# A change to a kernel

A Trainium2 kernel in raw Bass. Each change is traced through the code before it is run; then its result is given, and at the end why.

## The inputs

From the reference program:

~~~python
kernel_name = 'mk_decoder_postln_d4_seqx_r4_43de13'
~~~

The reference program's inputs, by name, type and shape:

~~~text
x: float32 [2, 1024, 256]
ctx_1024: float32 [2, 154, 256]
mask_1xSxS2_ff0: float32 [1, 1024, 154]
L0_attn_Wq: float32 [256, 256]
L0_attn_Wk: float32 [256, 256]
L0_attn_Wv: float32 [256, 256]
L0_attn_Wb: float32 [256, 4]
L0_attn_conv_q: float32 [256, 1, 4]
L0_attn_conv_k: float32 [256, 1, 4]
L0_attn_conv_v: float32 [256, 1, 4]
L0_attn_g: float32 [64]
L0_attn_Wo: float32 [256, 256]
L0_xattn_Wq: float32 [256, 256]
L0_xattn_bq: float32 [256]
L0_xattn_Wk: float32 [256, 16]
L0_xattn_bk: float32 [16]
L0_xattn_Wv: float32 [256, 16]
L0_xattn_bv: float32 [16]
L0_xattn_Wo: float32 [256, 256]
L0_xattn_bo: float32 [256]
L0_ffn_index_b: int32 [512]
L0_ffn_index_t: int32 [512]
L0_ffn_sw1: float32 [128, 256]
L0_ffn_sb1: float32 [128]
L0_ffn_sw2: float32 [128, 256]
L0_ffn_sb2: float32 [128]
L0_ffn_sw3: float32 [256, 128]
L0_ffn_sb3: float32 [256]
L0_ffn_s_ln_g: float32 [128]
L0_ffn_s_ln_b: float32 [128]
L0_ffn_sg_w: float32 [1, 256]
L0_ffn_sg_b: float32 [1]
L0_ffn_eg_w: float32 [8, 256]
L0_ffn_eg_b: float32 [8]
L0_ffn_exp_bias: float32 [8]
L0_ffn_ew1: float32 [8, 128, 256]
L0_ffn_eb1: float32 [8, 128]
L0_ffn_ew2: float32 [8, 128, 256]
L0_ffn_eb2: float32 [8, 128]
L0_ffn_ew3: float32 [8, 256, 128]
L0_ffn_eb3: float32 [8, 256]
L0_ffn_sel_ln_g: float32 [128]
L0_ffn_sel_ln_b: float32 [128]
L1_attn_W_dq: float32 [256, 64]
L1_attn_W_uq: float32 [64, 256]
L1_attn_q_ln_g: float32 [64]
L1_attn_q_ln_b: float32 [64]
L1_attn_W_dkv: float32 [256, 64]
L1_attn_W_ukv: float32 [64, 512]
L1_attn_kv_ln_g: float32 [64]
L1_attn_kv_ln_b: float32 [64]
L1_attn_W_o: float32 [256, 256]
L1_xattn_kernel_q: float32 [1, 1, 256, 256]
L1_xattn_kernel_k: float32 [1, 1, 256, 256]
L1_xattn_kernel_v: float32 [1, 1, 256, 256]
L1_xattn_bias_q: float32 [256]
L1_xattn_bias_k: float32 [256]
L1_xattn_bias_v: float32 [256]
L1_ffn_w_gate: float32 [1024, 256]
L1_ffn_w_up: float32 [1024, 256]
L1_ffn_w_down: float32 [256, 1024]
L2_attn_W_qkv: float32 [768, 256]
L2_attn_W_out: float32 [256, 256]
L2_xattn_Wq: float32 [256, 256]
L2_xattn_bq: float32 [256]
L2_xattn_Wk: float32 [256, 256]
L2_xattn_bk: float32 [256]
L2_xattn_Wv: float32 [256, 256]
L2_xattn_bv: float32 [256]
L2_xattn_Wo: float32 [256, 256]
L2_xattn_bo: float32 [256]
L2_ffn_wqkv: float32 [2, 256, 1536]
L2_ffn_q_scale: float32 [2, 64]
L2_ffn_k_scale: float32 [2, 64]
L2_ffn_wo: float32 [2, 512, 256]
L2_ffn_ln_g: float32 [2, 256]
L2_ffn_ln_b: float32 [2, 256]
L2_ffn_w1: float32 [2, 256, 1364]
L2_ffn_b1: float32 [2, 1364]
L2_ffn_w2: float32 [2, 682, 256]
L2_ffn_b2: float32 [2, 256]
L3_attn_W_in: float32 [256, 1024]
L3_attn_conv_w: float32 [512, 1, 4]
L3_attn_conv_b: float32 [512]
L3_attn_W_out: float32 [512, 256]
L3_xattn_Wq: float32 [256, 256]
L3_xattn_bq: float32 [256]
L3_xattn_Wkv: float32 [256, 512]
L3_xattn_bkv: float32 [512]
L3_xattn_Wo: float32 [256, 256]
L3_xattn_bo: float32 [256]
L3_ffn_Wg: float32 [8, 256]
L3_ffn_W1: float32 [8, 256, 1024]
L3_ffn_b1: float32 [8, 1024]
L3_ffn_W2: float32 [8, 1024, 256]
L3_ffn_b2: float32 [8, 256]
~~~

## The kernel

This version passes the check below. Parts that the changes do not touch are left out, as marked.

~~~python
from contextlib import ExitStack, contextmanager
import numpy as np
import concourse.bass as bass
from concourse import mybir
F32 = mybir.dt.float32
BF16 = mybir.dt.bfloat16
I32 = mybir.dt.int32
U32 = mybir.dt.uint32
ALU = mybir.AluOpType
ACT = mybir.ActivationFunctionType
AX = mybir.AxisListType.X
P = 128
B = 2
S = 1024
D = 256
DC = D // P
TOK = B * S
NT = TOK // P
BLK = 512
NB = TOK // BLK
TPB = BLK // P
CTX = 154
LN_EPS = 1e-5
NEG = -1e30
# ... lines 25 to 34 left out
    sems = {n: nc.alloc_semaphore(f"{n}_{nc.next_id()}") for n in names}
# ... lines 36 to 38 left out
def sbuf(es, nc, name, shape, dt=F32):
    return es.enter_context(nc.sbuf_tensor(f"{name}_{nc.next_id()}", shape, dt))
def spread(v, parts=P):
    return v.rearrange("(o n) -> o n", o=1).broadcast_to((parts, v.shape[0]))
def rows(a):
    a = np.asarray(a)
    return np.ascontiguousarray(a.reshape(a.shape[0] // P, P, -1).transpose(1, 0, 2))
# ... lines 46 to 48 left out
    width = [(0, 0)] * a.ndim
    width[axis] = (0, n - a.shape[axis])
# ... lines 51 to 54 left out
        def _(sp):
            sp.dma_start(K.XT[0][:], w["xT"]).then_inc(s["loaded"], 16)
            sp.dma_start(K.ctxT[:], w["ctxT"]).then_inc(s["loaded"], 16)
            sp.dma_start(K.Xtok[:], w["xtok"]).then_inc(s["loaded"], 16)
            sp.wait_ge(s["loaded"], 16 * 3)
# ... lines 60 to 84 left out
def finish(nc, K, wt, src, n_k, bias=None, relu=False):
# ... lines 86 to 134 left out
            def recip(p):
                dve.wait_ge(s["std_done"], p + 1)
                std = st[:, 2 * p:2 * p + 2, 8:9]
                dve.reciprocal(std, std).then_inc(s["recip_done"], 1)
# ... lines 139 to 158 left out
            def copy(t):
                act.wait_ge(s["back_turned"], t + 1)
                act.activation(xo[:, :, t * P:(t + 1) * P], back(t)[:, 0:D].rearrange("p (c k) -> p c k", c=2), ACT.Copy).then_inc(s["copied"], 1)
# ... lines 162 to 169 left out
    K.cur = 1 - K.cur
# ... lines 171 to 254 left out
    K.cur = 1 - K.cur
def project(nc, K, es, n_m, n_k, wt, src, evac_act, evac_dve, n_blk=NB, loads=(), width=lambda j: BLK):
    with phase(nc, K.sems, "loaded done act_out dve_out") as (block, s):
        steps = [(m, j) for m in range(n_m) for j in range(n_blk)]
        @block.sync
        def _(sp):
            for dst, srcd in loads:
                sp.dma_start(dst, srcd).then_inc(s["loaded"], 16)
# ... lines 263 to 297 left out
        def _(act):
            for dst, src in pairs[1::2]:
                act.dma_start(dst, src).then_inc(s["loaded"], 16)
# ... lines 301 to 303 left out
        def _(sp):
            sp.wait_ge(K.late, K.late_count)
def copy_to(dst, bias=None, relu=False):
# ... lines 307 to 309 left out
        return act.activation(dst(m, j), src, ACT.Relu if relu else ACT.Identity, bias=bias(m))
# ... lines 311 to 317 left out
def tile_of_block(xT):
    return lambda k, t: xT[:, k, t * P:(t + 1) * P]
def block_of(xT):
    return lambda k, j: xT[:, k, j * BLK:(j + 1) * BLK]
def ctx_values(nc, K, V, Wv, bias_row, relu, live=True):
# ... lines 323 to 355 left out
        QT = sbuf(es, nc, "QT", [P, DC, TOK])
        KT = sbuf(es, nc, "KT", [P, DC, B * 256])
        V = sbuf(es, nc, "V", [P, B, 2, D])
# ... lines 359 to 378 left out
            def _(act):
                for n in range(2 * NB):
                    act.wait_ge(s["done"], n + 1)
                    j, kt = divmod(n, 2)
                    act.activation(ST[:, kt, j * BLK:(j + 1) * BLK], K.bank[n][:], ACT.Relu, scale=float(D) ** -0.5).then_inc(s["relued"], 1)
# ... lines 384 to 392 left out
HD = D // HEADS
HPC = P // HD
# ... lines 395 to 398 left out
def middle(ap, n):
    return ap.unsqueeze(1).broadcast_to((ap.shape[0], n, ap.shape[1]))
def inner(ap, n):
    return ap.unsqueeze(2).broadcast_to((ap.shape[0], ap.shape[1], n))
def cross_attention(nc, K, w, pre, scale, slopes=None):
    with ExitStack() as es:
        Wo = sbuf(es, nc, "Wo", [P, DC, D])
        bo = sbuf(es, nc, "bo", [P, D])
        OT = sbuf(es, nc, "OT", [P, DC, TOK])
        with ExitStack() as inside:
# ... lines 409 to 412 left out
            with ExitStack() as temp:
                Wq, Wk, Wv = (sbuf(temp, nc, n, [P, DC, D]) for n in ("Wq", "Wk", "Wv"))
                bq, bk, bv = (sbuf(temp, nc, n, [P, DC]) for n in ("bq", "bk", "bv"))
                KT, VT = (sbuf(temp, nc, n, [P, DC, B * 256]) for n in ("KT", "VT"))
# ... lines 417 to 474 left out
                def _(pool):
                    for n in range(steps):
                        pool.wait_ge(s["recip_done"], n + 1)
                        pool.tensor_copy(Rx[:, n % 2, :].rearrange("p (h d) -> p h d", h=HPC), inner(st(n, 2), HD)).then_inc(s["recip_spread"], 1)
# ... lines 479 to 534 left out
                        dve.tensor_scalar(st(n, 0)[:, h0:h1], st(n, 0)[:, h0:h1], -scale, None, ALU.mult).then_inc(s["max_done"], 1)
# ... lines 536 to 624 left out
        K.rel = sbuf(es, nc, "rel", [P, S // P, CTX])
# ... lines 626 to 633 left out
        Wq, Wk, Wv, Wo = (sbuf(es, nc, n, [P, DC, D]) for n in ("Wq", "Wk", "Wv", "Wo"))
        bq, bk = (sbuf(es, nc, n, [P, DC]) for n in ("bq", "bk"))
        bv, bo = (sbuf(es, nc, n, [P, D]) for n in ("bv", "bo"))
        QT, OT = (sbuf(es, nc, n, [P, DC, TOK]) for n in ("QT", "OT"))
        KT = sbuf(es, nc, "KT", [P, DC, B * 256])
        V = sbuf(es, nc, "V", [P, B, 2, D])
# ... lines 640 to 649 left out
        scale = float(D) ** -0.5
        Pr = sbuf(es, nc, "probs", [P, 2, CTX])
        PT = sbuf(es, nc, "probsT", [P, 2, 2, BLK])
# ... lines 653 to 655 left out
            def _(pool):
                pool.memset(PT[:, :, 1, :], 0.0).then_inc(s["zeroed"], 1)
# ... lines 658 to 695 left out
                    dve.tensor_scalar(stat[:, t % 2, 0:1], stat[:, t % 2, 0:1], -scale, None, ALU.mult).then_inc(s["max_done"], 1)
                def output(j):
                    dve.wait_ge(s["pv_done"], j + 1)
                    for h in range(DC):
                        dve.tensor_copy(OT[:, h, j * BLK:(j + 1) * BLK], K.bank[4 + 2 * (j % 2) + h][:]).then_inc(s["out"], 1)
# ... lines 701 to 765 left out
    K.cur = 1 - K.cur
# ... lines 767 to 857 left out
        def _(pool):
            pool.iota(ints[:], pattern=[[1, n]], base=0, channel_multiplier=0).then_inc(s["counted"], 1)
        @block.vector
        def _(dve):
            dve.wait_ge(s["counted"], 1)
            dve.tensor_copy(dst, ints[:])
def L3_ffn(nc, K, w):
    xT = K.XT[K.cur]
# ... lines 866 to 918 left out
            def _(act):
                for k in range(len(groups)):
                    act.wait_ge(s["stats_done"], k + 1)
                    v = st[:, k * GT:(k + 1) * GT]
                    act.activation(v[:, :, 8:9], v[:, :, 1:2], ACT.Sqrt, bias=K.eps[:, 0:1]).then_inc(s["std_done"], 1)
# ... lines 924 to 930 left out
def route_tokens(nc, K, w, xT, x_rows, W1, W2, b1, weights_in, slot, ew, token_at, w_at):
    PAIRS = 2 * NT
    with ExitStack() as es:
# ... lines 934 to 955 left out
        with phase(nc, K.sems, names) as (block, s):
# ... lines 957 to 966 left out
            def _(pool):
                pool.iota(ints[:], pattern=[[1, P]], base=0, channel_multiplier=0).then_inc(s["counted"], 1)
                pool.iota(token_ints[:, 0], pattern=[[1, NT]], base=0, channel_multiplier=0).then_inc(s["counted"], 1)
                pool.iota(token_ints[:, 1], pattern=[[0, NT]], base=0, channel_multiplier=1).then_inc(s["counted"], 1)
# ... lines 971 to 1005 left out
            def _(dve):
# ... lines 1007 to 1053 left out
                past, first = tiles[:, c], tiles[:, 2]
# ... lines 1055 to 1168 left out
                pe.sem_inc(s["turned"], 2)
# ... lines 1170 to 1233 left out
def L1_ffn(nc, K, w):
    xT = K.XT[K.cur]
    n_w = INNER * D
    with ExitStack() as es:
# ... lines 1238 to 1242 left out
        with ExitStack() as inside:
            W = [sbuf(inside, nc, f"W{n}", [P, n_w // P]) for n in "gud"]
# ... lines 1245 to 1250 left out
                def _(sp):
                    for i, n in enumerate(("L1f_Wg", "L1f_Wu", "L1f_Wd")):
                        sp.dma_start(W[i][:], w[n].rearrange("p c n -> p (c n)")).then_inc(s["loaded"], 16)
# ... lines 1254 to 1308 left out
                def _(pool):
                    pool.memset(minus_round[:], -ROUND).then_inc(s["constant"], 1)
# ... lines 1311 to 1386 left out
                dve.sem_inc(s["scaled"], 1)
# ... lines 1388 to 1408 left out
def L2_attn_layout(i):
    W = np.asarray(i["L2_attn_W_qkv"]).T
    return {"L2a_W": rows(W), "L2a_Wo": rows(np.asarray(i["L2_attn_W_out"]).T)}
def L2_attn(nc, K, w):
    xT = K.XT[K.cur]
    NQ = 2 * DC
    with ExitStack() as es:
        Wo = sbuf(es, nc, "Wo", [P, DC, D])
        OT = sbuf(es, nc, "OT", [P, DC, TOK])
        with ExitStack() as inside:
            W = sbuf(inside, nc, "Wqkv", [P, DC, 3 * D])
            QT, KT, RT = (sbuf(inside, nc, n, [P, DC, TOK]) for n in ("QT", "KT", "recip_den"))
            same = sbuf(inside, nc, "same_head", [P, P])
            load(nc, K, (W[:], w["L2a_W"]), later=((Wo[:], w["L2a_Wo"]),))
            with ExitStack() as inn, phase(nc, K.sems, "done min_done exp_done out") as (block, s):
                low = sbuf(inn, nc, "low", [P, 2, BLK])
# ... lines 1425 to 1434 left out
                def _(dve):
                    dve.tensor_copy(same[:].rearrange("p (h d) -> p h d", d=HD), inner(K.head_rows[:], HD))
                    for n in range(len(steps) + 1):
# ... lines 1438 to 1441 left out
                            dve.tensor_scalar(low[:, n % 2, :], K.bank[n % 8][:], 0.0, None, ALU.min).then_inc(s["min_done"], 1)
                        if n > 0:
                            m, j = steps[n - 1]
                            dve.wait_ge(s["exp_done"], n)
                            dst = (QT if m < DC else KT)[:, m % DC, j * BLK:(j + 1) * BLK]
# ... lines 1447 to 1454 left out
                def _(act):
                    for n in range(len(steps)):
                        act.wait_ge(s["min_done"], n + 1)
                        act.activation(low[:, n % 2, :], low[:, n % 2, :], ACT.Exp).then_inc(s["exp_done"], 1)
# ... lines 1459 to 1486 left out
            Qh = sbuf(inside, nc, "Q_heads", [P, 2, HPC, P])
            Vh = sbuf(inside, nc, "V_heads", [P, 2, HPC, P])
# ... lines 1489 to 1491 left out
            with phase(nc, K.sems, "q_spread kv_done kv_out v_spread attn_done attn_out state_out o_done out") as (block, s):
# ... lines 1493 to 1495 left out
                def _(pe):
# ... lines 1497 to 1511 left out
                    for n in range(steps):
# ... lines 1513 to 1518 left out
                        first = t % 8 == 0
# ... lines 1520 to 1529 left out
                def _(act):
                    for n in range(steps):
                        act.wait_ge(s["kv_done"], n + 1)
                        act.activation(kv[:, n % 2, :], K.bank[2][:, 0:2 * P], ACT.Copy).then_inc(s["kv_out"], 1)
# ... lines 1534 to 1539 left out
                        pool.tensor_tensor(Vh[:, n % 2], middle(kv[:, n % 2, 0:P], HPC), K.head_cols[:], ALU.mult).then_inc(s["v_spread"], 1)
                @block.vector
                def _(dve):
# ... lines 1543 to 1546 left out
                        dve.tensor_tensor(Qh[:, n % 2], middle(QT[:, c, t * P:(t + 1) * P], HPC), inner(K.head_rows[:], P), ALU.mult).then_inc(s["q_spread"], 1)
                    def output(n):
                        t, c = divmod(n, DC)
                        dve.wait_ge(s["o_done"], n + 1)
                        dve.tensor_tensor(OT[:, c, t * P:(t + 1) * P], K.bank[3][:, 0:P], RT[:, c, t * P:(t + 1) * P], ALU.mult).then_inc(s["out"], 1)
# ... lines 1552 to 1572 left out
    with phase(nc, K.sems, "step") as (block, s):
# ... lines 1574 to 1582 left out
def feature_ln(nc, K, J, n, halves_, src, dst, g, b):
    with ExitStack() as es, phase(nc, K.sems, "mean_done centred squared var_done std_done normed out") as (block, s):
# ... lines 1585 to 1625 left out
        def _(act):
# ... lines 1627 to 1634 left out
            for j in range(n):
# ... lines 1636 to 1640 left out
                act.activation(std[:, j % 2, :], K.bank[2 + j % 2][:], ACT.Sqrt, bias=K.eps[:, 0:1]).then_inc(s["std_done"], 1)
# ... lines 1642 to 1645 left out
def feature_ln_rows(nc, K, J, n, halves_, src, dst, g, b):
    with ExitStack() as es, phase(nc, K.sems, "prepared mean_done centred squared var_done std_done recip_done spread normed out") as (block, s):
# ... lines 1648 to 1651 left out
        def _(pool):
            pool.memset(std[:], 0.0).then_inc(s["prepared"], 1)
            pool.memset(wide[:], 0.0).then_inc(s["prepared"], 1)
            pool.wait_ge(s["prepared"], 2)
            pool.tensor_copy(wide[:, n - 1:n], J[:, 0:1]).then_inc(s["prepared"], 1)
        @block.tensor
        def _(pe):
# ... lines 1659 to 1675 left out
            pe.wait_ge(s["recip_done"], 1)
            for j in range(n):
                if j >= 4:
                    pe.wait_ge(s["normed"], j - 3)
                pe.matmul(K.bank[4 + j % 4][:], K.ident[:, j:j + 1].broadcast_to((P, P)), std[:], start=True, stop=True).then_inc(s["spread"], 1)
        @block.vector
        def _(dve):
            for j in range(n):
                dve.wait_ge(s["mean_done"], j + 1)
                for h in range(halves_):
                    ins = dve.tensor_tensor(dst(j, h), src(j, h), K.bank[j % 2][:], ALU.subtract)
                ins.then_inc(s["centred"], 1)
            dve.wait_ge(s["std_done"], 1)
            dve.reciprocal(std[0:n, :], std[0:n, :]).then_inc(s["recip_done"], 1)
            for j in range(n):
                dve.wait_ge(s["spread"], j + 1)
                for h in range(halves_):
                    ins = dve.tensor_tensor(dst(j, h), dst(j, h), K.bank[4 + j % 4][:], ALU.mult)
                ins.then_inc(s["normed"], 1)
        @block.scalar
        def _(act):
            for j in range(n):
                act.wait_ge(s["centred"], j + 1)
                if j >= 2:
                    act.wait_ge(s["var_done"], j - 1)
                for h in range(halves_):
                    ins = act.activation(sq[:, j % 2, h, :], dst(j, h), ACT.Square)
                ins.then_inc(s["squared"], 1)
            act.wait_ge(s["var_done"], n)
            act.wait_ge(s["prepared"], 1)
            act.activation(std[0:n, :], K.bank[2][0:n, :], ACT.Sqrt, bias=K.eps[0:n, 0:1]).then_inc(s["std_done"], 1)
            for j in range(n):
                act.wait_ge(s["normed"], j + 1)
                for h in range(halves_):
                    act.activation(dst(j, h), dst(j, h), ACT.Identity, scale=g(j)[:, h:h + 1], bias=b(j)[:, h:h + 1])
LAT = D // 4
def L1_attn_layout(i):
# ... lines 1713 to 1734 stand in the diff
                load(nc, K, (Wd[:], w["L1a_Wd"]),
                     later=((uq[:], w["L1a_uq"]), (ukv[:], w["L1a_ukv"]), (g[:], w["L1a_g"]), (b[:], w["L1a_b"]), (Wo[:], w["L1a_Wo"])))
                block_mean(nc, K, J[:], LAT)
# ... lines 1738 to 1892 stand in the diff
def L0_ffn_layout(i):
    g = lambda n: np.asarray(i["L0_ffn_" + n])
    up = lambda a, sh: np.concatenate([rows(g(a)[e].T) for e in range(L0E)] + [rows(g(sh).T)], axis=2)
    vec = lambda a, sh: np.ascontiguousarray(np.concatenate([g(a), g(sh)[None]]).T)
    ln = lambda a, sh: np.stack([g(a), g(sh)], axis=1)
    return {"L0f_W1": up("ew1", "sw1"), "L0f_W2": up("ew2", "sw2"), "L0f_b1": vec("eb1", "sb1"), "L0f_b2": vec("eb2", "sb2"),
            "L0f_W3": np.concatenate([g("ew3").transpose(2, 0, 1).reshape(P, L0E * D), g("sw3").T], axis=1),
            "L0f_b3": np.concatenate([g("eb3"), g("sb3")[None]]), "L0f_sb3": np.asarray(g("sb3")),
            "L0f_g": ln("sel_ln_g", "s_ln_g"), "L0f_b": ln("sel_ln_b", "s_ln_b"),
            "L0f_Wgate": rows(np.concatenate([g("eg_w"), g("sg_w")]).T), "L0f_bgate": np.concatenate([g("eg_b"), g("sg_b")]),
            "L0f_ebias": g("exp_bias"), "L0f_ib": cols(g("index_b")), "L0f_it": cols(g("index_t")),
            "L0f_ibr": g("index_b"), "L0f_itr": g("index_t")}
def turn_tokens(nc, K):
    xo = K.XT[K.cur]
    with phase(nc, K.sems, "turned act_out dve_out") as (block, s):
        @block.tensor
        def _(pe):
            for t in range(NT):
                if t >= 8:
                    pe.wait_ge(s["act_out"] if t % 2 == 0 else s["dve_out"], (t - 8) // 2 + 1)
                for h in range(DC):
                    ins = pe.transpose(K.bank[t % 8][:, h * P:(h + 1) * P], K.Xtok[:, t, h * P:(h + 1) * P], K.ident[:])
                ins.then_inc(s["turned"], 1)
        @block.scalar
        def _(act):
            for t in range(0, NT, 2):
                act.wait_ge(s["turned"], t + 1)
                act.activation(xo[:, :, t * P:(t + 1) * P], K.bank[t % 8][:, 0:D].rearrange("p (c k) -> p c k", c=2), ACT.Copy).then_inc(s["act_out"], 1)
        @block.vector
        def _(dve):
            for t in range(1, NT, 2):
                dve.wait_ge(s["turned"], t + 1)
                dve.tensor_copy(xo[:, :, t * P:(t + 1) * P], K.bank[t % 8][:, 0:D].rearrange("p (c k) -> p c k", c=2)).then_inc(s["dve_out"], 1)
def L0_ffn(nc, K, w):
    xT = K.XT[K.cur]
# ... lines 1928 to 1930 left out
    with ExitStack() as es:
# ... lines 1932 to 1941 left out
        with ExitStack() as inn:
# ... lines 1943 to 1948 left out
            J = sbuf(inn, nc, "J", [P, P])
# ... lines 1950 to 1953 left out
            with ExitStack() as ix, phase(nc, K.sems, "loaded rows_out counted index_done picked turned out") as (block, s):
# ... lines 1955 to 1966 left out
                def _(sp):
                    sp.dma_start(pool_of_rows[0:TOK].rearrange("(t p) d -> p t d", p=P), K.Xtok[:]).then_inc(s["rows_out"], 16)
                    sp.dma_start(ints[:, 0], w["L0f_ib"]).then_inc(s["loaded"], 16)
                    sp.dma_start(ints[:, 1], w["L0f_it"]).then_inc(s["loaded"], 16)
                    sp.dma_start(intr[:, 0], spread(w["L0f_ibr"])).then_inc(s["loaded"], 16)
                    sp.dma_start(intr[:, 1], spread(w["L0f_itr"])).then_inc(s["loaded"], 16)
# ... lines 1973 to 2012 left out
                def _(act):
                    for q in range(PT4):
                        act.wait_ge(s["turned"], q + 1)
                        act.activation(XmT[:, :, q * P:(q + 1) * P], K.bank[q][:, 0:D].rearrange("p (c k) -> p c k", c=2), ACT.Copy).then_inc(s["out"], 1)
# ... lines 2017 to 2046 left out
            with ExitStack() as gt, phase(nc, K.sems, "scored biased sigma_done ready weights_done") as (block, s):
                sc = sbuf(gt, nc, "scores", [P, PT4, L0E + 1])
# ... lines 2049 to 2112 left out
            def _(act):
                act.wait_ge(s["turned"], 1)
                act.activation(gT[:], K.bank[0][0:L0E + 1, :], ACT.Copy).then_inc(s["turned_out"], 1)
                act.wait_ge(s["stats_done"], 1)
                act.activation(st[:, :, 8:9], st[:, :, 1:2], ACT.Sqrt, bias=K.eps[:, 0:1]).then_inc(s["std_done"], 1)
# ... lines 2118 to 2142 left out
            def _(sp):
                sp.wait_ge(s["added"], PT4 * (L0E + 1) + 1)
                sp.dma_start(pool_of_rows[TOK:TOK + PICKED].rearrange("(q p) d -> p q d", p=P), acc[:]).then_inc(s["stored"], 16)
                sp.wait_ge(s["stored"], 16)
# ... lines 2147 to 2149 left out
            def _(sp):
                sp.dma_start(pool_of_rows[0:TOK].rearrange("(t p) d -> p t d", p=P), K.Xtok[:]).then_inc(s["stored"], 16)
# ... lines 2152 to 2161 left out
NCH = TOK // CH
# ... lines 2163 to 2167 left out
def L0_attn(nc, K, w):
    xT = K.XT[K.cur]
    with ExitStack() as es:
        Wo = sbuf(es, nc, "Wo", [P, DC, D])
        OT = sbuf(es, nc, "OT", [P, DC, TOK])
        g4 = sbuf(es, nc, "g", [P, D])
        with ExitStack() as q_life:
            QK = sbuf(q_life, nc, "q_k_tokens", [P, NT, 2 * D])
            KV = sbuf(q_life, nc, "beta_k_v", [P, NT, 2 * D])
            beta = sbuf(q_life, nc, "beta", [P, NT, L0H])
            LEVELS = 6
            masks = sbuf(q_life, nc, "masks", [P, LEVELS + 1, P])
            with ExitStack() as inn:
                W = sbuf(inn, nc, "W", [P, DC, 3 * D])
# ... lines 2182 to 2191 left out
                with phase(nc, K.sems, names) as (block, s):
# ... lines 2193 to 2195 left out
                    def _(pool):
# ... lines 2197 to 2199 left out
                        for lv in range(LEVELS + 1):
# ... lines 2201 to 2204 left out
                            first, second = (0, 1) if lv < LEVELS else (1, 0)
# ... lines 2206 to 2238 left out
                    def _(act):
                        def take(m):
                            x, c, b = runs[m // 2]
                            t0 = b * (S // P) + (m % 2) * TPB
                            act.wait_ge(s["turned"], m + 1)
                            dst = (QK, QK, KV)[x]
# ... lines 2245 to 2278 left out
                with phase(nc, K.sems, "done") as (block, s):
# ... lines 2280 to 2286 left out
                    def _(act):
                        act.wait_ge(s["done"], 1)
                        act.activation(beta[:], K.bank[0][:, 0:NT * L0H].rearrange("p (t h) -> p t h", h=L0H), ACT.Sigmoid)
                with ExitStack() as nn, phase(nc, K.sems, "squared summed root recip") as (block, s):
                    heads = lambda v: v.rearrange("p (h d) -> p h d", h=L0H)
# ... lines 2292 to 2309 left out
                        dve.sem_inc(s["recip"], 1)
# ... lines 2311 to 2326 left out
            with ExitStack() as inn:
# ... lines 2328 to 2330 left out
                M, MT, X = (sbuf(inn, nc, n, [P, 2, GT, P]) for n in ("M", "M_T", "X"))
# ... lines 2332 to 2413 left out
            sums = sbuf(q_life, nc, "chunk_sums", [P, 2 * DC, NCH])
# ... lines 2415 to 2428 left out
                    pool.tensor_copy(wide[:, NCH - 2:NCH], pick[:]).then_inc(s["step"], 1)
# ... lines 2430 to 2448 left out
                def _(act):
                    for t in range(NT):
                        act.wait_ge(s["wu_done"], t + 1)
                        act.activation(KV[:, t, :], K.bank[t % 2][:], ACT.Copy).then_inc(s["wu_out"], 1)
# ... lines 2453 to 2532 left out
                        dve.scalar_tensor_tensor(out=O[:, t, :], in0=b_, scalar=dot[:, t:t + 1], in1=a, op0=ALU.mult, op1=ALU.add).then_inc(s["o_done"], 1)
# ... lines 2534 to 2542 left out
                        dve.tensor_tensor(v, v, inner(ms[:, t, :], D // L0H), ALU.mult).then_inc(s["scaled"], 1)
                @block.gpsimd
                def _(pool):
                    for t in range(NT):
                        pool.wait_ge(s["scaled"], t + 1)
                        pool.tensor_tensor(O[:, t, :], O[:, t, :], g4[:], ALU.mult).then_inc(s["o_normed"], 1)
# ... lines 2549 to 2562 left out
LH, LHD = 8, 64
LM = LH * LHD // P
HIDP = 6 * P
L2HID = 682
WINDOW = 128
def xpos_tables():
# ... lines 2569 to 2576 left out
    scale = np.power(base[None, :], power[:, None], dtype=f)
    scale = np.concatenate([scale, scale], axis=1)
# ... lines 2579 to 2582 left out
def L2_ffn_layout(i):
# ... lines 2584 to 2586 left out
    for l in range(L2D):
        two = lambda a, axis: np.concatenate([pad(a[..., :L2HID], axis, HIDP), pad(a[..., L2HID:], axis, HIDP)], axis=axis)
# ... lines 2589 to 2598 left out
        def _(act):
            act.activation(sh[:, 0, 1:], v[:, 0], ACT.Copy)
        @block.vector
        def _(dve):
            dve.tensor_copy(sh[:, 1, 1:], v[:, 1])
def local_qkv(nc, K, tile_of, W, tab, QT, KT, V):
    NTB = S // P
    N = 2 * NTB
# ... lines 2607 to 2611 left out
        heads = lambda v: v.rearrange("p (h d) -> p h d", h=LH)
# ... lines 2613 to 2689 left out
def local_attention(nc, K, b, QT, KT, V, half, window_mask, OT):
    NTB = S // P
    QK_SCALE = 8.0
    with ExitStack() as es, phase(nc, K.sems, "q_spread scored max_done exp_done recip_done normed turned pt_out_even pt_out_odd pv_done out") as (block, s):
        Qh = sbuf(es, nc, "Q_heads", [P, 2, LM, 2, P])
        Pr = sbuf(es, nc, "probs", [P, 2, LH, 2 * P])
        PT = sbuf(es, nc, "probsT", [P, LM, 4 * P])
        stat = sbuf(es, nc, "stat", [P, 2, 3, LH])
        keys = lambda t: slice(0 if t else P, 2 * P)
        pt_out = (s["pt_out_even"], s["pt_out_odd"])
# ... lines 2700 to 2745 left out
            def spread(t):
                if t >= 2:
                    dve.wait_ge(s["scored"], LM * (t - 1))
                for hh in range(2):
                    dve.tensor_scalar(Qh[:, t % 2, :, hh, :], QT[:, :, t * P:(t + 1) * P], half[:, hh:hh + 1], None, ALU.mult).then_inc(s["q_spread"], 1)
# ... lines 2751 to 2773 left out
                    dve.tensor_scalar(mx, mx, -QK_SCALE, None, ALU.mult).then_inc(s["max_done"], 1)
# ... lines 2775 to 2824 left out
        steps = [(h, j) for j in range(NB) for h in range(DC)]
        @block.tensor
        def _(pe):
            for n, (h, j) in enumerate(steps):
                for k in range(n_k):
                    ins = pe.matmul(K.bank[n][:], wt(k, h), src(k, j), start=(k == 0), stop=(k == n_k - 1))
                ins.then_inc(s["done"], 1)
# ... lines 2832 to 2840 left out
def L2_ffn(nc, K, w):
    x0, x1 = K.XT[K.cur], K.XT[1 - K.cur]
    with ExitStack() as es:
# ... lines 2844 to 2846 left out
        J = sbuf(es, nc, "J", [P, P])
# ... lines 2848 to 2850 left out
        with phase(nc, K.sems, "step") as (block, s):
# ... lines 2852 to 2862 left out
        for l in range(L2D):
            X = x0 if l == 0 else x1
# ... lines 2865 to 2875 left out
                    with phase(nc, K.sems, "step") as (block, s):
                        @block.vector
                        def _(dve):
                            for i in range(4):
                                dve.tensor_tensor(tab[:, i], tab[:, i], middle(sc[:, i, :], S // P), ALU.mult)
# ... lines 2881 to 2932 left out
                    with phase(nc, K.sems, "step") as (block, s):
                        @block.vector
                        def _(dve):
                            dve.tensor_tensor(x1[:, 0, :], x1[:, 0, :], x0[:, 0, :], ALU.add)
                        @block.gpsimd
                        def _(pool):
                            pool.tensor_tensor(x1[:, 1, :], x1[:, 1, :], x0[:, 1, :], ALU.add)
                    finish_features(nc, K, lambda k, h, j: W2[:, k, h * P:(h + 1) * P], block_of(GT), HIDP // P, b2, x1)
def program(nc, w, out, first=0, last=12):
    with ExitStack() as es:
        K = Fixed()
        K.sems, K.cur = [], 0
        K.out, K.stored = out, nc.alloc_semaphore("stored")
        K.late, K.late_count = nc.alloc_semaphore("late_weights"), 0
        K.XT = [sbuf(es, nc, f"XT{i}", [P, DC, TOK])[:] for i in range(2)]
        K.Xtok = sbuf(es, nc, "Xtok", [P, NT, D])
        K.ctxT = sbuf(es, nc, "ctxT", [P, DC, B, 256])
        K.ones = sbuf(es, nc, "ones", [P, 8 * P])
        K.ident = sbuf(es, nc, "ident", [P, P])
        K.identb = sbuf(es, nc, "identb", [P, P], BF16)
        K.causal_T = sbuf(es, nc, "causal_T", [P, P])
        K.head_cols = sbuf(es, nc, "head_cols", [P, 8, P])
        K.head_rows = sbuf(es, nc, "head_rows", [P, 8])
        K.above = sbuf(es, nc, "above", [P, P], BF16)
        K.below = sbuf(es, nc, "below", [P, P], BF16)
        K.live_keys = sbuf(es, nc, "live_keys", [P, 1])
        K.eps = sbuf(es, nc, "eps", [P, 1])
        K.psum = es.enter_context(nc.psum_tensor("psum", [P, 8, BLK], F32))
        K.bank = [K.psum[:, i, :] for i in range(8)]
# ... lines 2962 to 2967 left out
                def _(sp):
                    sp.dma_start(out.rearrange("b (t p) d -> p (b t) d", p=P), K.Xtok[:]).then_inc(K.stored, 16)
                    sp.wait_ge(K.stored, 16)
# ... lines 2971 to 2994 left out
~~~

## The check

Each version is built for the chip and then run in the instruction-level simulator with its race detector on. The run must end, and the outputs must be finite and agree with the reference within bounds. A version can fail by a data race, a semaphore race, a deadlock, NaN or inf, wrong values, a read of memory that it has not written, or a refusal by the build. The simulator fills memory that was never written with NaN and refuses most reads of bytes that still belong to an earlier tile.

## Change 1, to the kernel above

~~~diff
--- before.py
+++ after.py
@@ -1713,22 +1713,77 @@
     g = lambda n: np.asarray(i["L1_attn_" + n])
     uq = pad(g("W_uq"), 0, P)
     ukv = np.concatenate([np.zeros((LAT, 2 * D), np.float32), g("W_ukv")])
-    return {"L1a_Wd": rows(np.concatenate([g("W_dq"), g("W_dkv")], axis=1)), "L1a_uq": uq, "L1a_ukv": ukv,
+    turned = np.roll(np.arange(D).reshape(DC, P), HALF_TURN, axis=1).ravel()
+    return {"L1a_Wd": rows(np.concatenate([g("W_dq"), g("W_dkv")], axis=1)), "L1a_uq": np.concatenate([uq, uq[:, turned]], axis=1),
+            "L1a_ukv": np.concatenate([ukv, ukv[:, 0:D][:, turned]], axis=1),
             "L1a_g": np.concatenate([g("q_ln_g"), g("kv_ln_g")]).reshape(P, 1), "L1a_b": np.concatenate([g("q_ln_b"), g("kv_ln_b")]).reshape(P, 1),
             "L1a_Wo": rows(g("W_o").T)}
+HALF_TURN = P // 2
+HEAD_ORDER = (0, 2, 4, 6, 1, 3, 5, 7)
+QUAD = 4
+def L1_attn_projections(nc, K, cT, uq, ukv, sign, Q, Qt, KT, V):
+    c_block = lambda j: cT[:, j * BLK:(j + 1) * BLK]
+    jobs = []
+    for c in range(DC):
+        for j in range(NB):
+            cols = slice(j * BLK, (j + 1) * BLK)
+            jobs.append(("Q", uq[:, c * P:(c + 1) * P], c_block(j), [Q[:, par, c, cols] for par in range(2)]))
+            if j % 2 == 1:
+                jobs.append(("Q", uq[:, D + c * P:D + (c + 1) * P], c_block(j), [Qt[:, par, c, j // 2, :] for par in range(2)]))
+            k0 = 2 * D if j % 2 == 1 else 0
+            jobs.append(("K", ukv[:, k0 + c * P:k0 + (c + 1) * P], c_block(j), [KT[:, c, cols]]))
+    for t in range(NT):
+        jobs.append(("V", cT[:, t * P:(t + 1) * P], ukv[:, D:2 * D], [V[:, par, :, t, :] for par in range(2)]))
+    with phase(nc, K.sems, "zeroed done act_out dve_out") as (block, s):
+        @block.gpsimd
+        def _(pool):
+            for par in range(2):
+                pool.memset(V[:, par].rearrange("p c t k -> p (c t k)"), 0.0).then_inc(s["zeroed"], 1)
+        @block.tensor
+        def _(pe):
+            for n, (kind, lhsT, rhs, dsts) in enumerate(jobs):
+                if n >= 8:
+                    pe.wait_ge(s["act_out"] if n % 2 == 0 else s["dve_out"], (n - 8) // 2 + 1)
+                width = D if kind == "V" else BLK
+                pe.matmul(K.bank[n % 8][:, 0:width], lhsT, rhs, start=True, stop=True).then_inc(s["done"], 1)
+        def evacuate(eng, n, copy, scaled, out):
+            kind, _, _, dsts = jobs[n]
+            eng.wait_ge(s["done"], n + 1)
+            for par, dst in enumerate(dsts):
+                if kind == "Q":
+                    ins = scaled(dst, K.bank[n % 8][:], sign[:, par:par + 1])
+                elif kind == "K":
+                    ins = copy(dst, K.bank[n % 8][:])
+                else:
+                    eng.wait_ge(s["zeroed"], 2)
+                    heads = lambda ap: ap.rearrange("p c (g two d) -> p c g two d", two=2, d=HD)[:, :, :, par, :]
+                    ins = copy(heads(dst), heads(K.bank[n % 8][:, 0:D].rearrange("p (c k) -> p c k", c=DC)))
+            ins.then_inc(out, 1)
+        @block.scalar
+        def _(act):
+            for n in range(0, len(jobs), 2):
+                evacuate(act, n, lambda d, x: act.activation(d, x, ACT.Copy), lambda d, x, m: act.activation(d, x, ACT.Copy, scale=m), s["act_out"])
+        @block.vector
+        def _(dve):
+            for n in range(1, len(jobs), 2):
+                evacuate(dve, n, lambda d, x: dve.tensor_copy(d, x), lambda d, x, m: dve.tensor_scalar(d, x, m, None, ALU.mult), s["dve_out"])
 def L1_attn(nc, K, w):
     xT = K.XT[K.cur]
     QT_ = S // P
+    OT = K.XT[1 - K.cur]
     with ExitStack() as es:
         Wo = sbuf(es, nc, "Wo", [P, DC, D])
-        OT = sbuf(es, nc, "OT", [P, DC * TOK])
         with ExitStack() as inside:
-            QT, KT = (sbuf(inside, nc, n, [P, DC * TOK]) for n in ("QT", "KT"))
-            V = sbuf(inside, nc, "V", [P, DC, NT, P])
+            Q = sbuf(inside, nc, "Q", [P, 2, DC, TOK])
+            Qt = sbuf(inside, nc, "Q_turned", [P, 2, DC, B, BLK])
+            V = sbuf(inside, nc, "V", [P, 2, DC, NT, P])
+            masked = sbuf(inside, nc, "masked", [P, P], BF16)
+            sign = sbuf(inside, nc, "sign", [P, 2])
+            scale = float(HD) ** -0.5
             with ExitStack() as inn:
                 Wd = sbuf(inn, nc, "Wd", [P, DC, P])
-                uq = sbuf(inn, nc, "uq", [P, D])
-                ukv = sbuf(inn, nc, "ukv", [P, 2 * D])
+                uq = sbuf(inn, nc, "uq", [P, 2 * D])
+                ukv = sbuf(inn, nc, "ukv", [P, 3 * D])
                 g, b = (sbuf(inn, nc, n, [P, 1]) for n in ("g", "b"))
                 cT = sbuf(inn, nc, "latents", [P, TOK])
                 J = sbuf(inn, nc, "J", [P, P])
@@ -1738,155 +1793,150 @@
                 cb = lambda j: cT[:, j * BLK:(j + 1) * BLK]
                 project(nc, K, inn, 1, DC, lambda k, m: Wd[:, k, :], block_of(xT), *copy_to(lambda m, j: cb(j)))
                 arrive(nc, K)
-                feature_ln(nc, K, J[:], NB, 1, lambda j, h: cb(j), lambda j, h: cb(j), lambda j: g[:], lambda j: b[:])
-                for dst, W in ((QT, uq), (KT, ukv)):
-                    project(nc, K, inn, DC, 1, lambda k, m: W[:, m * P:(m + 1) * P], lambda k, j: cb(j),
-                            *copy_to(lambda m, j: dst[:, m * TOK + j * BLK:m * TOK + (j + 1) * BLK]))
-                with phase(nc, K.sems, "done out") as (block, s):
-                    @block.tensor
-                    def _(pe):
-                        for t in range(NT):
-                            if t >= 8:
-                                pe.wait_ge(s["out"], t - 7)
-                            pe.matmul(K.bank[t % 8][:, 0:D], cT[:, t * P:(t + 1) * P], ukv[:, D:2 * D], start=True, stop=True).then_inc(s["done"], 1)
+                with phase(nc, K.sems, "step") as (block, s):
                     @block.vector
                     def _(dve):
-                        for t in range(NT):
-                            dve.wait_ge(s["done"], t + 1)
-                            dve.tensor_copy(V[:, :, t, :], K.bank[t % 8][:, 0:D].rearrange("p (c k) -> p c k", c=DC)).then_inc(s["out"], 1)
-            Vh = sbuf(inside, nc, "V_heads", [P, QT_, HPC, P])
-            Qh = sbuf(inside, nc, "Q_heads", [P, 2, HPC, P])
-            Sc = sbuf(inside, nc, "scores", [P, 2, S])
-            zero = sbuf(inside, nc, "zero_marks", [P, S])
-            PT = sbuf(inside, nc, "probsT", [P, 2, S])
-            mx = sbuf(inside, nc, "max", [P, 2])
+                        dve.tensor_scalar(masked[:], K.above[:], -1.0, None, ALU.mult)
+                        dve.tensor_reduce(sign[:], K.head_rows[:].rearrange("p (g two) -> p two g", two=2), AX, ALU.add)
+                        dve.drain()
+                        dve.tensor_scalar(sign[:], sign[:], -scale, None, ALU.mult)
+                feature_ln(nc, K, J[:], NB, 1, lambda j, h: cb(j), lambda j, h: cb(j), lambda j: g[:], lambda j: b[:])
+                KT = xT
+                L1_attn_projections(nc, K, cT, uq, ukv, sign, Q, Qt, KT, V)
+            ROT, SLOTS = 3, 6
+            Sc = sbuf(inside, nc, "scores", [P, ROT, S])
+            zero = sbuf(inside, nc, "zero_marks", [P, 2, S])
+            PT = sbuf(inside, nc, "probsT", [P, SLOTS, S])
+            low = sbuf(inside, nc, "min", [P, ROT])
             sums = sbuf(inside, nc, "sums", [P, 2, HPC])
-            rec = sbuf(inside, nc, "recip", [P, HPC])
+            rec = sbuf(inside, nc, "recip", [P, 2, HPC])
             Rx, RT = (sbuf(inside, nc, n, [P, 2, P]) for n in ("recip_spread", "recipT"))
-            scale = float(HD) ** -0.5
-            N = QT_ * HPC
-            names = "q_spread scored max_done exp_done turned pt_out v_spread r_spread pv_done o_done rt_out out"
+            units = [(c, b, q) for c in range(DC) for b in range(B) for q in range(QT_)]
+            steps = [(u, h) for u in range(len(units)) for h in HEAD_ORDER]
+            N, U = len(steps), len(units)
+            keys_of = lambda i: (units[steps[i][0]][2] + 1) * P
+            names = "scored min_done exp_done turned pt_out pv_done recip_done r_spread r_turned rt_out out"
             with phase(nc, K.sems, names) as (block, s):
                 sc = lambda i: K.psum[:, 2 * (i % 2):2 * (i % 2) + 2, :].rearrange("p b k -> p (b k)")
-                ob = lambda q: K.bank[6 + q % 2]
-                def slot_free(eng, sem, u, per, i):
-                    if i >= 2:
-                        eng.wait_ge(sem, u * per + i - 1)
-                def turn_over(eng, u, *pairs):
-                    for sem, per in pairs:
-                        eng.wait_ge(sem, u * per + per)
+                turned = K.psum[:, 4:6, :].rearrange("p b k -> p (b k)")
+                ob = lambda u: K.bank[6 + u % 2]
                 @block.gpsimd
                 def _(pool):
-                    with pool.Fori(0, DC * B) as u:
-                        for kt in range(QT_):
-                            src = V[:].rearrange("p c t k -> p (c t k)")[:, bass.ds(u * (QT_ * P) + kt * P, P)]
-                            pool.tensor_tensor(Vh[:, kt], middle(src, HPC), K.head_cols[:], ALU.mult).then_inc(s["v_spread"], 1)
-                        turn_over(pool, u, (s["pv_done"], N))
+                    for u in range(U):
+                        pool.wait_ge(s["recip_done"], u + 1)
+                        if u >= 2:
+                            pool.wait_ge(s["r_turned"], u - 1)
+                        pool.tensor_copy(Rx[:, u % 2, :].rearrange("p (h d) -> p h d", h=HPC), inner(rec[:, u % 2, :], HD)).then_inc(s["r_spread"], 1)
                 @block.tensor
                 def _(pe):
-                    with pe.Fori(0, DC * B) as u:
-                        def score(i):
-                            q, h = divmod(i, HPC)
-                            if h == 0:
-                                pe.wait_ge(s["q_spread"], u * QT_ + q + 1)
-                            slot_free(pe, s["max_done"], u, N, i)
-                            n = (q + 1) * P
-                            for o in range(0, n, BLK):
-                                e = min(n, o + BLK)
-                                pe.matmul(sc(i)[:, o:e], Qh[:, q % 2, h, :], KT[:, bass.ds(u * S + o, e - o)], start=True, stop=(e < n),
-                                          skip_group_check=True)
-                            pe.matmul(sc(i)[:, n - P:n], K.identb[:], K.above[:], start=False, stop=True, skip_group_check=True).then_inc(s["scored"], 1)
-                        def values(i):
-                            q, h = divmod(i, HPC)
-                            pe.wait_ge(s["pt_out"], u * N + i + 1)
-                            if h == 0:
-                                pe.wait_ge(s["v_spread"], u * QT_ + q + 1)
-                                slot_free(pe, s["out"], u, QT_, q)
-                            for kt in range(q + 1):
-                                ins = pe.matmul(ob(q)[:, 0:P], Vh[:, kt, h, :], PT[:, i % 2, kt * P:(kt + 1) * P], start=(h == 0 and kt == 0),
-                                                stop=(h == HPC - 1 and kt == q))
-                            ins.then_inc(s["pv_done"], 1)
-                            if h == HPC - 1:
-                                pe.wait_ge(s["r_spread"], u * QT_ + q + 1)
-                                pe.transpose(ob(q)[:, P:2 * P], Rx[:, q % 2, :], K.ident[:]).then_inc(s["o_done"], 1)
-                        score(0)
-                        for i in range(N):
-                            if i + 1 < N:
-                                score(i + 1)
-                            pe.wait_ge(s["exp_done"], u * N + i + 1)
-                            if i > 0:
-                                pe.wait_ge(s["pt_out"], u * N + i)
-                            for kt in range(i // HPC + 1):
-                                ins = pe.transpose(K.bank[4 + kt // 4][:, (kt % 4) * P:(kt % 4 + 1) * P], Sc[:, i % 2, kt * P:(kt + 1) * P], K.ident[:])
-                            ins.then_inc(s["turned"], 1)
-                            if i > 0:
-                                values(i - 1)
-                        values(N - 1)
-                        turn_over(pe, u, (s["max_done"], N), (s["out"], QT_))
+                    def score(i):
+                        u, h = steps[i]
+                        c, b, q = units[u]
+                        g, par, n = h // 2, h % 2, keys_of(i)
+                        here = slice(32 * g, 32 * g + 32)
+                        there = slice(32 * ((g + 2) % 4), 32 * ((g + 2) % 4) + 32)
+                        t0 = b * S + q * P
+                        if i >= 2:
+                            pe.wait_ge(s["min_done"], i - 1)
+                        first = min(n, BLK)
+                        pe.matmul(sc(i)[:, 0:first], Q[here, par, c, t0:t0 + P], KT[here, c, b * S:b * S + first],
+                                  start=True, stop=(n > BLK), skip_group_check=True)
+                        if n > BLK:
+                            pe.matmul(sc(i)[:, BLK:n], Qt[there, par, c, b, (q - TPB) * P:(q - TPB + 1) * P], KT[there, c, b * S + BLK:b * S + n],
+                                      start=True, stop=False, skip_group_check=True)
+                        pe.matmul(sc(i)[:, n - P:n], K.identb[:], masked[:], start=False, stop=True, skip_group_check=True).then_inc(s["scored"], 1)
+                    def turn(i):
+                        pe.wait_ge(s["exp_done"], i + 1)
+                        if i >= 1:
+                            pe.wait_ge(s["pt_out"], i)
+                        for kt in range(keys_of(i) // P):
+                            ins = pe.transpose(turned[:, kt * P:(kt + 1) * P], Sc[:, i % ROT, kt * P:(kt + 1) * P], K.ident[:])
+                        ins.then_inc(s["turned"], 1)
+                    def values(quad):
+                        i0 = quad * QUAD
+                        u = steps[i0][0]
+                        c, b, q = units[u]
+                        pe.wait_ge(s["pt_out"], i0 + QUAD)
+                        first, last = steps[i0][1] == HEAD_ORDER[0], steps[i0 + QUAD - 1][1] == HEAD_ORDER[-1]
+                        if first and u >= 2:
+                            pe.wait_ge(s["out"], u - 1)
+                        for kt in range(q + 1):
+                            for i in range(i0, i0 + QUAD):
+                                h = steps[i][1]
+                                g = slice(32 * (h // 2), 32 * (h // 2) + 32)
+                                ins = pe.matmul(ob(u)[g, 0:P], V[:, h % 2, c, b * QT_ + kt, g], PT[:, i % SLOTS, kt * P:(kt + 1) * P],
+                                                start=(first and kt == 0), stop=(last and kt == q), skip_group_check=True)
+                        ins.then_inc(s["pv_done"], 1)
+                        if last:
+                            pe.wait_ge(s["r_spread"], u + 1)
+                            pe.transpose(ob(u)[:, P:2 * P], Rx[:, u % 2, :], K.ident[:]).then_inc(s["r_turned"], 1)
+                    score(0)
+                    score(1)
+                    for i in range(N):
+                        turn(i)
+                        if i + 2 < N:
+                            score(i + 2)
+                        if i % QUAD == 0 and i > 0:
+                            values(i // QUAD - 1)
+                    values(N // QUAD - 1)
                 @block.vector
                 def _(dve):
-                    with dve.Fori(0, DC * B) as u:
-                        def spread(q):
-                            if q >= 2:
-                                dve.wait_ge(s["scored"], u * N + (q - 1) * HPC)
-                            dve.tensor_tensor(Qh[:, q % 2], middle(QT[:, bass.ds(u * S + q * P, P)], HPC), inner(K.head_rows[:], P), ALU.mult).then_inc(s["q_spread"], 1)
-                        def output(q):
-                            dve.wait_ge(s["rt_out"], u * QT_ + q + 1)
-                            dve.tensor_tensor(OT[:, bass.ds(u * S + q * P, P)], ob(q)[:, 0:P], RT[:, q % 2, :], ALU.mult).then_inc(s["out"], 1)
-                        def recip(q):
-                            dve.wait_ge(s["exp_done"], u * N + (q + 1) * HPC)
-                            slot_free(dve, s["o_done"], u, QT_, q)
-                            dve.reciprocal(rec[:], sums[:, q % 2, :])
-                            dve.drain()
-                            dve.tensor_copy(Rx[:, q % 2, :].rearrange("p (h d) -> p h d", h=HPC), inner(rec[:], HD)).then_inc(s["r_spread"], 1)
-                        spread(0)
-                        for i in range(N):
-                            q, h = divmod(i, HPC)
-                            n = (q + 1) * P
-                            if h == 2 and q + 1 < QT_:
-                                spread(q + 1)
-                            slot_free(dve, s["turned"], u, N, i)
-                            dve.wait_ge(s["scored"], u * N + i + 1)
-                            dve.tensor_scalar(zero[:, 0:n], sc(i)[:, 0:n], 0.0, NEG, ALU.is_equal, ALU.mult)
-                            dve.drain()
-                            dve.tensor_tensor_reduce(Sc[:, i % 2, 0:n], sc(i)[:, 0:n], zero[:, 0:n], 1.0, NEG, ALU.add, ALU.max, mx[:, i % 2:i % 2 + 1])
-                            dve.drain()
-                            dve.tensor_scalar(mx[:, i % 2:i % 2 + 1], mx[:, i % 2:i % 2 + 1], -scale, None, ALU.mult).then_inc(s["max_done"], 1)
-                            if q > 0 and h == 0:
-                                recip(q - 1)
-                            if q > 0 and h == 2:
-                                output(q - 1)
-                        recip(QT_ - 1)
-                        output(QT_ - 1)
-                        turn_over(dve, u, (s["turned"], N), (s["o_done"], QT_))
+                    def recip(u):
+                        dve.wait_ge(s["exp_done"], (u + 1) * HPC)
+                        if u >= 2:
+                            dve.wait_ge(s["r_spread"], u - 1)
+                        dve.reciprocal(rec[:, u % 2, :], sums[:, u % 2, :]).then_inc(s["recip_done"], 1)
+                    def output(u):
+                        c, b, q = units[u]
+                        dve.wait_ge(s["rt_out"], u + 1)
+                        t0 = b * S + q * P
+                        dve.tensor_tensor(OT[:, c, t0:t0 + P], ob(u)[:, 0:P], RT[:, u % 2, :], ALU.mult).then_inc(s["out"], 1)
+                    for i in range(N):
+                        u, pos = divmod(i, HPC)
+                        n = keys_of(i)
+                        dve.wait_ge(s["scored"], i + 1)
+                        if i >= ROT:
+                            dve.wait_ge(s["turned"], i - ROT + 1)
+                        if i >= 2:
+                            dve.wait_ge(s["min_done"], i - 1)
+                        dve.tensor_scalar(zero[:, i % 2, 0:n], sc(i)[:, 0:n], 0.0, -NEG, ALU.is_equal, ALU.mult)
+                        dve.drain()
+                        dve.tensor_tensor_reduce(Sc[:, i % ROT, 0:n], sc(i)[:, 0:n], zero[:, i % 2, 0:n], 1.0, -NEG, ALU.add, ALU.min,
+                                                 low[:, i % ROT:i % ROT + 1]).then_inc(s["min_done"], 1)
+                        if u > 0 and pos == 1:
+                            recip(u - 1)
+                        if u > 0 and pos == 4:
+                            output(u - 1)
+                    recip(U - 1)
+                    output(U - 1)
                 @block.scalar
                 def _(act):
-                    with act.Fori(0, DC * B) as u:
-                        def exp(i):
-                            q, h = divmod(i, HPC)
-                            act.wait_ge(s["max_done"], u * N + i + 1)
-                            if h == 0:
-                                slot_free(act, s["r_spread"], u, QT_, q)
-                            p = Sc[:, i % 2, 0:(q + 1) * P]
-                            act.activation(p, p, ACT.Exp, bias=mx[:, i % 2:i % 2 + 1], scale=scale, accum_out=sums[:, q % 2, h:h + 1]).then_inc(s["exp_done"], 1)
-                        def turn_recip(q):
-                            act.wait_ge(s["o_done"], u * QT_ + q + 1)
-                            act.activation(RT[:, q % 2, :], ob(q)[:, P:2 * P], ACT.Copy).then_inc(s["rt_out"], 1)
-                        exp(0)
-                        for i in range(N):
-                            q, h = divmod(i, HPC)
-                            n = (q + 1) * P
-                            act.wait_ge(s["turned"], u * N + i + 1)
-                            slot_free(act, s["pv_done"], u, N, i)
-                            act.activation(PT[:, i % 2, 0:n], K.psum[:, 4:6, :].rearrange("p b k -> p (b k)")[:, 0:n], ACT.Copy).then_inc(s["pt_out"], 1)
-                            if i + 1 < N:
-                                exp(i + 1)
-                            if q > 0 and h == 0:
-                                turn_recip(q - 1)
-                        turn_recip(QT_ - 1)
-                        turn_over(act, u, (s["r_spread"], QT_), (s["pv_done"], N))
-        OTv = OT[:].rearrange("p (c t) -> p c t", c=DC)
-        finish(nc, K, lambda k, t: Wo[:, k, :], tile_of_block(OTv), DC)
+                    def exp(i):
+                        u, h = steps[i]
+                        act.wait_ge(s["min_done"], i + 1)
+                        if i % HPC == 0 and u >= 2:
+                            act.wait_ge(s["recip_done"], u - 1)
+                        p = Sc[:, i % ROT, 0:keys_of(i)]
+                        act.activation(p, p, ACT.Exp, bias=low[:, i % ROT:i % ROT + 1], scale=-1.0, accum_out=sums[:, u % 2, h:h + 1]).then_inc(s["exp_done"], 1)
+                    def turn_recip(u):
+                        act.wait_ge(s["r_turned"], u + 1)
+                        if u >= 2:
+                            act.wait_ge(s["out"], u - 1)
+                        act.activation(RT[:, u % 2, :], ob(u)[:, P:2 * P], ACT.Copy).then_inc(s["rt_out"], 1)
+                    exp(0)
+                    for i in range(N):
+                        u, pos = divmod(i, HPC)
+                        n = keys_of(i)
+                        if i + 1 < N:
+                            exp(i + 1)
+                        act.wait_ge(s["turned"], i + 1)
+                        if i >= SLOTS:
+                            act.wait_ge(s["pv_done"], (i - SLOTS) // QUAD + 1)
+                        act.activation(PT[:, i % SLOTS, 0:n], turned[:, 0:n], ACT.Copy).then_inc(s["pt_out"], 1)
+                        if u > 0 and pos == 1:
+                            turn_recip(u - 1)
+                    turn_recip(U - 1)
+        finish(nc, K, lambda k, t: Wo[:, k, :], tile_of_block(OT), DC)
 L0E = 8
 PICKED = 512
 PT4 = PICKED // P
~~~

### Trace

1. Diff inventory.
- `L1_attn_layout`: `L1a_uq` becomes 2D wide and `L1a_ukv` 3D wide, with rolled column copies.
- `L1_attn_projections`: new. Touches Q, Qt, KT, V, banks 0-7, and semaphores zeroed, done, act_out, dve_out.
- `L1_attn` head: OT becomes `K.XT[1 - K.cur]`. Q, Qt, V double by parity; `masked` and `sign` are new.
- Preparation: one vector phase makes `masked` and `sign`. KT becomes `xT`.
- Attention: four Foris become unrolled loops. Sc has 3 slots, PT 6, zero 2. Scores use banks 0-3, turned 4-5, ob 6-7, with eleven semaphores.
- `finish` reads OT inside XT.

2. Is the roll right? D/HEADS heads with HPC = 8 (`head_rows` is [P, 8]) give HD = 16. `np.roll(..., 64)` puts original row p-64 at p, so group g of 32 rows lands in group (g+2)%4, which is `there`. A roll of 64 rows is four heads, so parity stays and the same `sign` column serves Qt. K turned columns start at 2D in `np.concatenate([ukv, ...])`, matching `k0 = 2 * D`. V is still D:2D.

3. Which halves are turned? KT is turned for j = 1, 3, the second 512 keys of each batch. Qt exists for j = 1, 3 at index j//2 = b. Score uses Q with keys 0:first (unturned), and Qt only when n > 512, so q >= 4 and `(q - TPB)` runs 0 to 3. All indices are in range.

4. `sign`: the sum over g of `head_rows[:, 2g+par]` is 1 on rows of that parity. A `dve.drain()` precedes the in-place multiply by -0.25. The two multiplies and the reduce each write new bytes, and the phase ends before the projections read them. `masked` is -above, so masked keys become large positive. Then `ALU.min` with start 1e30 gives low = min(-s), and `exp(-x + low)` with `scale=-1.0` equals exp(s - max). The zero mark is +1e30, whose exponential is 0. The factor 0.25 is exact, so equality with zero is unchanged. Signs agree.

5. Projection jobs: per c, 4 Q + 2 turned + 4 K = 10, hence 20, plus 16 V = 36. Job 8 waits act_out 1 (job 0), job 9 waits dve_out 1, and job 35 waits dve_out (27//2)+1 = 14, the fourteenth odd job, 27. That is the right owner of bank 3. Scalar and vector engines evacuate different banks. V columns are copied after `zeroed` reaches 2, both memsets, and one par fills only its own 16-column groups. The pointer scale on `ACT.Copy` is an operand the instruction takes; whether the builder objects to it with Copy, the Trainium skill does not say.

6. KT over xT: the last printed reader of xT is the `project` phase, already ended. Does `finish` need it? Its body is mostly left out. The printed copy writes `xo[:, :, t*P:(t+1)*P]` after `back_turned` t+1. If xo is the other XT, it is OT itself. Tile t of OT is read by tile t's matmuls, from which that copy descends, and the other tiles are disjoint. The residual source is not printed.

7. Score operands: a 32-partition lhsT and rhs share a start partition of 0, 32, 64 or 96. The TensorE page of the Trainium skill allows those row tiles. Could two row tiles meet in one bank? With q = 5, head 0: rows 0-31 go to bank 2(i%2), rows 64-95 to the next bank. The mask matmul takes all 128 rows, so it overlaps either tile's rows and cannot run beside it. The next score uses the other bank pair. No meeting there; score(i+2) comes back to this pair with other rows, but only after `min_done` i+1, which follows score(i)'s matmuls.

8. Accumulation bits. For n <= 512 the one start covers the bank and the mask adds. For n > 512 each bank has its own start, and the mask's columns n-128:n lie in the second. In `values`, the first quad has heads 0, 2, 4, 6, hence quadrants 0-3, each with start at kt = 0. The PSUM page of the Trainium skill makes the cleared region bank × quadrant written, so the four starts do not disturb each other. The second quad, heads 1, 3, 5, 7, adds; its V has zeros in the even head's columns, so both heads come out right. The reciprocal transpose clears bits only after the unit's last matmul, and unit u+2 starts anew. Column tiles may share a bank on disjoint partitions.

9. Slots on scores: score(i) waits min_done i-1, so vector step i-2 has read the banks. turn(i) waits pt_out i, so banks 4-5 are free. Vector step i = 3 waits turned 1, so Sc and low slot 0 are past exp(0) and turn(0). Zero slot i%2 waits min_done i-1, the reduce of i-2.

10. PT: copy i = 6 waits pv_done 1 (quad 0 holds 0-3); i = 9 also 1, for index 3; i = 10 waits 2, for index 4. i = 255 waits 63, quad 62, issued at PE i = 252. The count is incremented by the last matmul of the quad, and matmuls complete in program order.

11. Does unit 0's end hang? PE at i = 8 does turn(8), score(10) (min_done 9), then values(1), pt_out 8, then r_spread 1. Vector step 9 needs scored 10 (from PE i = 7), turned 7 and min_done 8, all met; then recip(0) needs exp_done 8, met. GpSimd spreads and PE goes on. Scalar i = 9: exp(10) needs min_done 11, whose step 10 needs turned 8 and scored 11, both met. turned 10 comes after values(1); then `turn_recip(0)`. Vector output(0) at i = 12 finds rt_out 1. No cycle.

12. Reuse at a middle unit, u = 2: exp(16) waits recip_done 1, freeing sums slot 0. recip(2) waits r_spread 1, GpSimd waits r_turned 1, `turn_recip(2)` waits out 1, and values(4) at PE i = 20 waits out 1, posted at step 12. All owners match. End: N = 256, the loop issues quads 0-62, and the tail issues 63. recip(31) needs exp_done 256, then r_spread 32, r_turned 32, rt_out 32, and output(31) closes.

13. ob banks: scalar reads after r_turned, vector after rt_out, so no two engines share the bank. The vector reduce has one PSUM input, `sc(i)`, and zero in SBUF; GpSimd touches only rec and Rx.

14. Space per partition: Q 32, Qt 16, V 32, Sc 12, zero 8, PT 24, spreads about 2, Wo 2, and fixed printed buffers about 62 KiB. That is near 190 KiB against about 208. During projections the small weights and 8 KiB of latents replace Sc, zero and PT. It fits, barring unseen fixed tensors.

15. Weighing: no printed line fails. The riskiest new access is OT living in the buffer that `finish` probably writes; the tile-wise `back_turned` wait closes it as far as shown. Residual risk lies in the hidden body of `finish` and in the builder's view of the Copy scale and partition slices. The forecast is a pass.

Verdict before the run: it passes the check (chance of passing: 79 in 100).

### Result

The version passed the check. It also gave the right result on a Trainium2 chip.

## Why change 1 passed

A near version failed with a data race:

~~~text
RaceCondition: Single-core race (core 0)
WRITE(zero_marks_7858) without proper synchronization with prior op READ(zero_marks_7858) which is DVE instruction #1115, but this WRITE is only synchronized with DVE instructions through #1114.
Prior Instruction I-11847 : DVE TENSOR_TENSOR_REDUCE_ADD_MIN out=[dt.float32@scores_7857_set:[[3072, 128], [1, 128]], dt.float32@min_7860_set:[[3, 128], [1, 1]]] in=[dt.float32@psum_set:[[4096, 128], [1, 128]], dt.float32@zero_marks_7858_set:[[1024, 128], [1, 128]], 1000000000000000000000000000000, 1] isa_opcode=174 verify=True op_name=TENSOR_TENSOR_REDUCE_ADD_MIN rd1_en=True subdim=0 shape=CustomDveShape.TTSS imm2=0.0 row=2 perf_max=0 stateful=False 
[cut]
~~~

From that version to this one:

~~~diff
--- before.py
+++ after.py
@@ -1806,5 +1806,5 @@
             ROT, SLOTS = 3, 6
             Sc = sbuf(inside, nc, "scores", [P, ROT, S])
-            zero = sbuf(inside, nc, "zero_marks", [P, S])
+            zero = sbuf(inside, nc, "zero_marks", [P, 2, S])
             PT = sbuf(inside, nc, "probsT", [P, SLOTS, S])
             low = sbuf(inside, nc, "min", [P, ROT])
@@ -1898,7 +1898,9 @@
                         if i >= ROT:
                             dve.wait_ge(s["turned"], i - ROT + 1)
-                        dve.tensor_scalar(zero[:, 0:n], sc(i)[:, 0:n], 0.0, -NEG, ALU.is_equal, ALU.mult)
+                        if i >= 2:
+                            dve.wait_ge(s["min_done"], i - 1)
+                        dve.tensor_scalar(zero[:, i % 2, 0:n], sc(i)[:, 0:n], 0.0, -NEG, ALU.is_equal, ALU.mult)
                         dve.drain()
-                        dve.tensor_tensor_reduce(Sc[:, i % ROT, 0:n], sc(i)[:, 0:n], zero[:, 0:n], 1.0, -NEG, ALU.add, ALU.min,
+                        dve.tensor_tensor_reduce(Sc[:, i % ROT, 0:n], sc(i)[:, 0:n], zero[:, i % 2, 0:n], 1.0, -NEG, ALU.add, ALU.min,
                                                  low[:, i % ROT:i % ROT + 1]).then_inc(s["min_done"], 1)
                         if u > 0 and pos == 1:
~~~

The tightest reuse is the vector engine's own scratch `zero`. Each step writes it with `dve.tensor_scalar(zero[:, i % 2, 0:n], ...)`, and `dve.tensor_tensor_reduce` then reads it. The `dve.drain()` stands between those two, so it orders the read after the write. Nothing drains between step i-1's reduce and step i's new write.

The near version had one slot. Its message names the pair: the write of `zero_marks` against the TENSOR_TENSOR_REDUCE_ADD_MIN read, DVE instruction #1115, with synchronisation only through #1114. `score(i)` waits `min_done` i-1, so the vector engine's `scored` wait covers the reduce of step i-2, not that of i-1.

This version has `[P, 2, S]` slots, so step i overwrites what step i-2 read, and `dve.wait_ge(s["min_done"], i - 1)` is met only when reduce i-2 has completed. For i = 2 that is value 1, from reduce 0. By the printed code, the chain through `scored` already orders the same pair, so the second slot is the essential part; either edit alone is not run.

That these two accesses on the same engine need synchronisation comes from the message; the printed part names no drain, and that a drain would supply it is inferred from the `dve.drain()` that stands before the reduce. The VectorE page agrees for read-after-write; for a write after a read the message alone speaks.

The trace in hindsight. Step 9 decided it: the zero slot waits for the reduce of i-2. It gave this one clause and step 15 ranked OT as the riskier access.

Step 4 is false in "The two multiplies and the reduce each write new bytes": the second multiply rewrites `sign` in place, kept safe by the `dve.drain()` before it. The other counts hold on recount: 36 jobs, N = 256, `pv_done` 63 at i = 255, and about 190 KiB.

Step 6 guessed at the left-out body of `finish`, and step 14 left unseen fixed tensors open. The pass settles in the simulator that OT in the other XT, the pointer scale on `ACT.Copy`, the 32-row slices and the space are accepted; the chip's result was right too.

To carry over. When scratch is written and read by one vector queue in an unrolled loop, check that a completion wait or an explicit drain covers the last reader of the same slot before the next write; a drain between the write and its own reader does not cover that reader.
